# A change to a kernel

A Trainium2 kernel in raw Bass. Each change is traced through the code before it is run; then its result is given, and at the end why.

## The inputs

From the reference program:

~~~python
kernel_name = 'mk_gnn_preln_d2_gnn_r8_868b84'
~~~

The reference program's inputs, by name, type and shape:

~~~text
x: float32 [10000, 64]
src: int32 [160000]
dst: int32 [160000]
edge_attr_64: float32 [160000, 64]
L0_gnn_encW: float32 [64, 64]
L0_gnn_encb: float32 [64]
L0_gnn_eencW: float32 [64, 64]
L0_gnn_eencb: float32 [64]
L0_gnn_convW1: float32 [4, 64, 128]
L0_gnn_convb1: float32 [4, 128]
L0_gnn_convLnG: float32 [4, 128]
L0_gnn_convLnB: float32 [4, 128]
L0_gnn_convW2: float32 [4, 128, 64]
L0_gnn_convb2: float32 [4, 64]
L0_gnn_t: float32 [4]
L0_gnn_normG: float32 [4, 64]
L0_gnn_normB: float32 [4, 64]
L0_gnn_linW: float32 [64, 64]
L0_gnn_linb: float32 [64]
L1_gnn_WQ: float32 [64, 64]
L1_gnn_bQ: float32 [64]
L1_gnn_WK: float32 [64, 64]
L1_gnn_bK: float32 [64]
L1_gnn_WE: float32 [64, 64]
L1_gnn_bE: float32 [64]
L1_gnn_WV: float32 [64, 64]
L1_gnn_bV: float32 [64]
~~~

## The kernel

This version passes the check below. Parts that the changes do not touch are left out, as marked.

~~~python
from contextlib import ExitStack
import concourse.bass as bass
from concourse import mybir
N, E, D = 10000, 160000, 64
L, H = 4, 8
P = 128
EP = E // P
T = 25
NCH = EP // T
NPAIR = NCH // 2
NP = 125
NJ = N // NP
G = 8
NG = NJ // G
NGP = NG // 2
W = T + 1
WM = T + 2
HB = 128
HR = -(-N // HB)
BIG = 1.0e30
EPS, LN_EPS = 1e-7, 1e-5
C = 2
GATH = 16 * T
NGATH = 16 * G
INV_SQRT_HD = (D // H) ** -0.5
F32, I32, BF16 = mybir.dt.float32, mybir.dt.int32, mybir.dt.bfloat16
ALU, ACT, AX = mybir.AluOpType, mybir.ActivationFunctionType, mybir.AxisListType
def gnn_kernel(nc, a, out):
    ctx = ExitStack()
    with ctx:
        def sb(name, shape, dt=F32):
            return ctx.enter_context(nc.sbuf_tensor(name, shape, dt))
        def sem(name):
            return ctx.enter_context(nc.semaphore(name))
        def dram(name, shape, dt=F32):
            return nc.dram_tensor(name, shape, dt, kind="Internal").ap()
        def flat(t):
            return t[:, :, :].rearrange("p a b -> p (a b)")
        def groups(t, c):
            return t.rearrange("p (g c) -> p g c", c=c)
        xtab = dram("xtab", (N, D))
# ... lines 42 to 56 left out
        encw = sb("encw", [D + 1, D])
        linw = sb("linw", [D + 1, D])
        kvqw = sb("kvqw", [D + 1, 3 * D])
        w1 = sb("w1", [D + 1, L * 2 * D])
        w1m = sb("w1m", [D + 1, L])
        w2 = sb("w2", [2 * D, L * D])
        b2 = sb("b2", [1, L * D])
        lng = sb("lng", [2 * D, L])
        lnb = sb("lnb", [2 * D, L])
        tcol = sb("tcol", [P, L])
        ng = sb("ng", [NP, L * D])
        nb = sb("nb", [NP, L * D])
        ones1 = sb("ones1", [1, P])
        epscol = sb("epscol", [P, 1])
        attr = [sb(f"attr{s}", [D + 1, T * P]) for s in range(2)]
        idx = [sb(f"idx{s}", [P, T], I32) for s in range(2)]
        kvg = [sb(f"kvg{s}", [P, T, 2 * D]) for s in range(2)]
        rows = [sb(f"rows{s}", [P, T, 2 * D]) for s in range(2)]
        zbuf = sb("zbuf", [P, D, T])
# ... lines 76 to 109 left out
        nd = [kvg[s][0:NP, 0:G, :] for s in range(2)]
        xold = [groups(flat(rows[s])[0:NP, 0:G * D], D) for s in range(2)]
        xnew = [groups(flat(rows[s])[0:NP, G * D:2 * G * D], D) for s in range(2)]
        kvq = [groups(flat(rows[s])[0:NP, 2 * G * D:5 * G * D], 3 * D) for s in range(2)]
        recd = groups(flat(zbuf)[0:NP, 0:G * D], D)
        h0 = groups(flat(zbuf)[0:NP, G * D:2 * G * D], D)
        h0T = sb("h0T", [D + 1, G * P])
        sqb = groups(flat(mbuf[0])[0:NP, 0:2 * G * D], 2 * D)
        hn = groups(flat(mbuf[1])[0:NP, 0:2 * G * D], 2 * D)
        hrT = flat(wbuf)[:, 0:G * P]
        lnx = groups(flat(dscan)[0:NP, 0:G * D], D)
        lnsq = groups(flat(dscan)[0:NP, G * D:2 * G * D], D)
        ss, std, rstd = (sb(n, [NP, G]) for n in ("ss", "std", "rstd"))
        mu, ss2, std2, rstd2 = (sb(n, [NP, G]) for n in ("mu", "ss2", "std2", "rstd2"))
        PS = ctx.enter_context(nc.psum_tensor("PS", [P, 4096], F32))
        ea = [PS[:, s * 2048:s * 2048 + T * D].rearrange("p (t c) -> p t c", c=D) for s in range(2)]
        psT = PS[0:D, 0:G * P].rearrange("p (g c) -> p g c", c=P)
        psH = PS[0:NP, 1024:2048].rearrange("p (g c) -> p g c", c=2 * D)
        psN = PS[:, 2048:3072].rearrange("p (g c) -> p g c", c=P)
        psX = PS[0:NP, 3072:3072 + G * D].rearrange("p (g c) -> p g c", c=D)
# ... lines 130 to 172 left out
        x3 = x_res[:, :].rearrange("p (j c) -> p j c", c=D)
# ... lines 174 to 176 left out
        dp_in, zero_done, onehots, hist, passT, offs = (sem(n) for n in "dp_in zero_done onehots hist passT offs".split())
# ... lines 178 to 181 left out
        ea_done, z_done, m_done, l_done, flag_done = (sem(n) for n in "ea_done z_done m_done l_done flag_done".split())
        s_done, w_done, hadd_done, hred_done, hmax_done, cs_done = (
            sem(n) for n in "s_done w_done hadd_done hred_done hmax_done cs_done".split())
        er_done, fr_done, e_done, f_done = (sem(n) for n in "er_done fr_done e_done f_done".split())
        me_done, d_done, n_done, cd_done, cn_done, rows_done = (
            sem(n) for n in "me_done d_done n_done cd_done cn_done rows_done".split())
        reset_done = sem("reset_done")
        tail_done, br_pe, br_dve, br_act = (sem(n) for n in "tail_done br_pe br_dve br_act".split())
        head_in, head_out = sem("head_in"), sem("head_out")
        nidx_in = [sem(f"nidx_in{s}") for s in range(2)]
        nd_in = [sem(f"nd_in{s}") for s in range(2)]
        xold_in = [sem(f"xold_in{s}") for s in range(2)]
        xnew_out = [sem(f"xnew_out{s}") for s in range(2)]
        rec_done, agg_done, h0_done, h0T_done, h0c_done, hw1_done, sq_done, ss_done, std_done, rstd_done = (
            sem(n) for n in "rec_done agg_done h0_done h0T_done h0c_done hw1_done sq_done ss_done std_done rstd_done".split())
        hn_done, hnT_done, hr_done, hw2_done, xadd_done = (
            sem(n) for n in "hn_done hnT_done hr_done hw2_done xadd_done".split())
        ln_dve, ln_std, aff_done, xnew_done = (sem(n) for n in "ln_dve ln_std aff_done xnew_done".split())
        p_ln, p_std, p_h, p_hT, p_hc, p_x, p_new = (
            sem(n) for n in "p_ln p_std p_h p_hT p_hc p_x p_new".split())
        p_out = [sem(f"p_out{s}") for s in range(2)]
        q_in = [sem(f"q_in{s}") for s in range(2)]
        q_free = sem("q_free")
        q_out = [sem(f"q_out{s}") for s in range(2)]
# ... lines 206 to 210 left out
        keep_done, qv_done, qsc_done, qc_done, kq_done, sr_done, c1_done, c2_done, ex_done, msg_done, ssc_done, sc_done, ro_done = (
            sem(n) for n in ("keep_done qv_done qsc_done qc_done kq_done sr_done c1_done c2_done ex_done msg_done "
                             "ssc_done sc_done ro_done").split())
# ... lines 214 to 218 left out
        o_done = sem("o_done")
        LNK = 7
        BRK = 13
        NW = 20
        block = ctx.enter_context(nc.Block())
        held = {e: sem(f"held_{e}") for e in ("sp", "pool", "act", "pe", "dve")}
        def hold(eng, name):
            eng.sem_inc(held[name], 1)
        @block.sync
        def _(sp):
            sp.dma_start(dst_i, dst_v).then_inc(dst_in, 16)
            sp.dma_start(x_res[:, :], x_v.rearrange("p j c -> p (j c)")).then_inc(x_in, 16)
            loads = [
# ... lines 232 to 235 left out
                (kvqw[0:D, 0:D], a["WK"]), (kvqw[D:D + 1, 0:D], a["bK"].unsqueeze(0)),
                (kvqw[0:D, D:2 * D], a["WV"]), (kvqw[D:D + 1, D:2 * D], a["bV"].unsqueeze(0)),
                (kvqw[0:D, 2 * D:3 * D], a["WQ"]), (kvqw[D:D + 1, 2 * D:3 * D], a["bQ"].unsqueeze(0)),
                (w1[0:D, :].rearrange("k (l n) -> k l n", l=L), a["convW1"].rearrange("l k n -> k l n")),
                (w1[D:D + 1, :], a["convb1"].rearrange("l n -> (l n)").unsqueeze(0)),
                (w2[:, :].rearrange("k (l n) -> k l n", l=L), a["convW2"].rearrange("l k n -> k l n")),
                (b2[:, :], a["convb2"].rearrange("l n -> (l n)").unsqueeze(0)),
                (lng[:, :], a["convLnG_T"]), (lnb[:, :], a["convLnB_T"]),
            ]
            assert len(loads) == NW
            for dst, src in loads:
                sp.dma_start(dst, src).then_inc(w_in, 16)
            sp.dma_start(tcol[:, :], a["t"].partition_broadcast(P)).then_inc(w_in, 16)
            for dst, src in ((ng, a["normG"]), (nb, a["normB"])):
                sp.dma_start(dst[:, 0:(L - 1) * D], src[1:L, :].rearrange("l c -> (l c)").partition_broadcast(NP)).then_inc(w_in, 16)
                sp.dma_start(dst[:, (L - 1) * D:], src[0, :].partition_broadcast(NP)).then_inc(w_in, 16)
            sp.wait_ge(dve_pro, 1)
            sp.dma_start(dprev[1:P, :], dst_v[0:P - 1, EP - 1:EP], allow_slow_non_contiguous=True).then_inc(dp_in, 16)
            sp.wait_ge(dve_pro, 2)
            sp.dma_start(ndrows[E:E + 1, :], nrow).then_inc(const_out, 16)
# ... lines 256 to 259 left out
            with sp.Fori(0, NGP) as i:
                for s in range(2):
                    q = sp.snap(i * 2 + s)
                    sp.wait_ge(p_new, q + 1)
                    sp.dma_start(xtab_v[:, bass.ds(q * G, G), :], xnew[s]).then_inc(p_out[s], 16)
            sp.wait_ge(dve_pro, 5)
            sp.dma_start(cnttab, cntbuf).then_inc(cnt_out, 16)
# ... lines 267 to 271 left out
            sp.wait_ge(tab_out, 32)
            def load_chunk(c, g, u, s):
                sp.wait_ge(ea_done, g + 1)
                sp.dma_start(attr[s][0:D, :], attrT[:, c, :]).then_inc(attr_in[s], 16)
                sp.wait_ge(z_done, g + 1)
                sp.dma_start(idx[s][:, :], src_v[:, bass.ds(c * T, T)]).then_inc(idx_in[s], 16)
            def load_group(layer, j, s):
                u = sp.snap(layer * NGP + j)
                sp.wait_ge(h0_done, u * 2 + s + 1)
                sp.dma_start(nidx[s][:, :], endtab[:, bass.ds((j * 2 + s) * G, G)]).then_inc(nidx_in[s], 16)
                sp.dma_start(xold[s], xtab_v[:, bass.ds((j * 2 + s) * G, G), :]).then_inc(xold_in[s], 16)
            def store_group(layer, j, s):
                sp.wait_ge(xnew_done, layer * NG + j * 2 + s + 1)
                sp.dma_start(xtab_v[:, bass.ds((j * 2 + s) * G, G), :], xnew[s]).then_inc(xnew_out[s], 16)
            with sp.Fori(0, L) as layer:
                with sp.Fori(0, NPAIR) as i:
                    for s in range(2):
                        c = sp.snap(i * 2 + s)
                        load_chunk(c, sp.snap(layer * NCH + c), sp.snap(layer * NPAIR + i), s)
                for s in range(2):
                    sp.wait_ge(stored[s], layer * (16 * NPAIR) + 16 * (NPAIR + 1))
                for s in range(2):
                    load_group(layer, 0, s)
                with sp.Fori(0, NGP - 1) as j:
                    for s in range(2):
                        store_group(layer, j, s)
                        load_group(layer, j + 1, s)
                for s in range(2):
                    store_group(layer, NGP - 1, s)
            with sp.Fori(0, NGP) as i:
                for s in range(2):
                    q = sp.snap(i * 2 + s)
                    sp.wait_ge(q_kc, q + 1)
                    for n in range(2):
                        sp.wait_ge(xnew_out[n], 16 * (L * NGP + 1))
                    sp.dma_start(xold[s], xtab_v[:, bass.ds(q * G, G), :]).then_inc(q_in[s], 16)
                    sp.dma_start(xnew[s], x_v[:, bass.ds(q * G, G), :]).then_inc(q_in[s], 16)
                    sp.wait_ge(q_free, q + 1)
                    hold(sp, "sp")
                    sp.dma_start(nidx[s][:, :], starttab[:, bass.ds(q * G, G)]).then_inc(q_in[s], 16)
            for s in range(2):
                sp.wait_ge(q_sc[s], NGP * NGATH)
                sp.wait_ge(q_out[s], NGP * 32 + 32)
            with sp.Fori(0, NPAIR) as i:
                for s in range(2):
# ... lines 317 to 320 left out
            for s in range(2):
                sp.wait_ge(ms_out[s], 16 * (NPAIR + 1))
            def load_out(j, s):
                sp.wait_ge(o_done, j * 2 + s + 1)
                sp.dma_start(nidx[s][:, :], endtab[:, bass.ds((j * 2 + s) * G, G)]).then_inc(o_idx[s], 16)
            def store_out(j, s):
                sp.wait_ge(o_done, j * 2 + s + 1 + C)
                sp.dma_start(out_v[:, bass.ds((j * 2 + s) * G, G), :], xnew[s]).then_inc(o_out[s], 16)
# ... lines 329 to 427 left out
        def _(act):
# ... lines 429 to 438 left out
            def flags_and_logits(c, g, s, layer):
                act.wait_ge(s_done, g + C)
                act.activation(flagx[:, :, 1:T + 1],
                               start_f[:, bass.ds(c * T + 1, T)].unsqueeze(1).to_broadcast([P, D, T]),
                               ACT.Copy, scale=-BIG).then_inc(flag_done, 1)
                act.wait_ge(m_done, g + 1 + C)
                act.wait_ge(cs_done, g + C)
                hold(act, "act")
                act.activation(lbuf[:, :, 1:T + 1], mbuf[s][:, :, :], ACT.Copy, scale=tcol[:, bass.ds(layer, 1)]).then_inc(l_done, 1)
            def exponentials(g):
                act.wait_ge(w_done, g + 1 + C)
                act.wait_ge(cn_done, g + C)
                act.activation(ebuf[:, :, 1:W], wbuf[:, :, :], ACT.Relu, scale=-1.0).then_inc(er_done, 1)
                act.activation(fbuf[:, :, 1:W], wbuf[:, :, :], ACT.Relu).then_inc(fr_done, 1)
                act.wait_ge(er_done, g + 1 + C)
                act.activation(ebuf[:, :, 1:W], ebuf[:, :, 1:W], ACT.Exp, scale=-1.0).then_inc(e_done, 1)
                act.wait_ge(fr_done, g + 1 + C)
                act.activation(fbuf[:, :, 1:W], fbuf[:, :, 1:W], ACT.Exp, scale=-1.0).then_inc(f_done, 1)
            def store_rows(c, g, u, s):
                act.wait_ge(n_done, g + 1 + C)
                act.wait_ge(stored[s], u * 16 + 16)
                act.activation(rows[s][:, :, 0:D].rearrange("p t c -> p c t"), nscan[:, :, 1:W], ACT.Copy)
                act.activation(rows[s][:, :, D:2 * D].rearrange("p t c -> p c t"), dscan[:, :, 1:W], ACT.Copy).then_inc(rows_done, 1)
                act.wait_ge(rows_done, g + 1 + C)
                act.dma_start(nd_v[:, bass.ds(c * T, T), :], rows[s][:, :, :]).then_inc(stored[s], 16)
            with act.Fori(0, L) as layer:
                g0 = act.snap(layer * NCH)
                u0 = act.snap(layer * NPAIR)
                act.wait_ge(reset_done, layer + 1)
                flags_and_logits(0, g0, 0, layer)
                exponentials(g0)
# ... lines 470 to 479 left out
                store_rows(NCH - 1, g0 + (NCH - 1), u0 + (NPAIR - 1), 1)
                act.activation(tailr[:, :, :], smax[:, :, T].unsqueeze(1).to_broadcast([P, 2, D]), ACT.Copy).then_inc(tail_done, 1)
                act.wait_ge(br_dve, layer * BRK + 4)
                act.activation(g12[:, :, :], g12[:, :, :], ACT.Exp).then_inc(br_act, 1)
                act.wait_ge(br_dve, layer * BRK + 10)
                act.activation(ab[:, :, :], ab[:, :, :], ACT.Exp).then_inc(br_act, 1)
                with act.Fori(0, NG) as j:
                    q = act.snap(layer * NG + j)
                    act.wait_ge(h0T_done, q + 1)
                    act.activation(h0T[0:D, :].rearrange("p (g c) -> p g c", c=P)[:, :, 0:NP], psT[:, :, 0:NP], ACT.Copy).then_inc(h0c_done, 1)
                    act.wait_ge(hw1_done, q + 1)
                    act.activation(sqb, psH, ACT.Square).then_inc(sq_done, 1)
                    act.wait_ge(ss_done, q + 1)
                    act.activation(std[:, :], ss[:, :], ACT.Sqrt, bias=epscol[0:NP, :], scale=1.0 / (2 * D)).then_inc(std_done, 1)
                    act.wait_ge(hnT_done, q + 1)
                    act.activation(hrT.rearrange("p (g c) -> p g c", c=P)[:, :, 0:NP], psN[:, :, 0:NP], ACT.Relu,
                                   bias=lnb[:, bass.ds(layer, 1)], scale=lng[:, bass.ds(layer, 1)]).then_inc(hr_done, 1)
                    act.wait_ge(ln_dve, q * LNK + 5)
                    act.activation(std2[:, :], ss2[:, :], ACT.Sqrt, bias=epscol[0:NP, :], scale=1.0 / D).then_inc(ln_std, 1)
            for s in range(2):
                act.sem_inc(q_out[s], 32)
            with act.Fori(0, NGP) as i:
                for s in range(2):
                    q = act.snap(i * 2 + s)
                    act.wait_ge(q_hT, q + 1)
                    act.activation(h0T[0:D, :].rearrange("p (g c) -> p g c", c=P)[:, :, 0:NP], psT[:, :, 0:NP], ACT.Copy).then_inc(q_hc, 1)
                    act.wait_ge(q_ln, q * LNK + 5)
                    act.activation(std2[:, :], ss2[:, :], ACT.Sqrt, bias=epscol[0:NP, :], scale=1.0 / D).then_inc(q_std, 1)
                    act.wait_ge(q_h2T, q + 1)
                    act.activation(h0T[0:D, :].rearrange("p (g c) -> p g c", c=P)[:, :, 0:NP], psT[:, :, 0:NP], ACT.Copy).then_inc(q_h2c, 1)
                    act.wait_ge(q_kvq, q + 1)
                    act.wait_ge(q_out[s], i * 32 + 32)
                    act.wait_ge(q_free, q + 1)
                    act.activation(kvq[s], psK[:, :, 0:3 * D], ACT.Copy).then_inc(q_kc, 1)
                    act.wait_ge(q_kc, q + 1 + C)
                    act.dma_start(kvtab_v[:, bass.ds(q * G, G), :], kvq[s][:, :, 0:2 * D]).then_inc(q_out[s], 16)
                    act.dma_start(qtab_v[:, bass.ds(q * G, G), :], kvq[s][:, :, 2 * D:3 * D]).then_inc(q_out[s], 16)
            act.wait_ge(a_reset, 1)
            with act.Fori(0, NPAIR) as i:
                for s in range(2):
                    c = act.snap(i * 2 + s)
                    act.wait_ge(ssc_done, c + C)
                    act.activation(keepx[:, :, 1:W], start_f[:, bass.ds(c * T, T)].unsqueeze(1).to_broadcast([P, D, T]),
                                   ACT.Copy, bias=1.0, scale=-1.0).then_inc(keep_done, 1)
# ... lines 524 to 534 left out
        def _(pe):
            pe.sem_inc(ea_done, C)
            pe.sem_inc(hist, C)
            def transposes(out, rows_, last):
                hold(pe, "pe")
                for k in range(G):
                    ins = pe.transpose(out[:, k, 0:NP], rows_[:, k, :], ident[0:NP, 0:NP])
                ins.then_inc(last, 1)
# ... lines 543 to 555 left out
            with pe.Fori(0, NPAIR) as i:
                for s in range(2):
                    pe.wait_ge(onehots, i * 2 + s + 1 + C)
                    for k in range(T):
                        ins = pe.matmul(psHist, oh_hi[s][:, k, :], oh_lo[s][:, k, :], start=False, stop=False)
                    ins.then_inc(hist, 1)
            pe.matmul(psHist, zero_b[:, 0:HR], zero_b, start=False, stop=True).then_inc(hist, 1)
            pe.wait_ge(dve_pro, 6)
            pe.matmul(psOff, tri[0:NP, 0:NP], cum[:, NJ - 1:NJ], start=True, stop=True).then_inc(offs, 1)
            def edge_terms(g, u, s, weight):
                pe.wait_ge(attr_in[s], u * 16 + 16)
                pe.wait_ge(z_done, g + 1)
                for k in range(T):
                    ins = pe.matmul(ea[s][:, k, :], attr[s][:, k * P:(k + 1) * P], weight[:, :], start=True, stop=True)
                ins.then_inc(ea_done, 1)
            pe.wait_ge(dve_pro, 8)
            with pe.Fori(0, L) as layer:
# ... lines 573 to 576 left out
                pe.wait_ge(cn_done, layer * NCH + NCH + C)
                pe.transpose(psA, tailr[:, :, :].rearrange("p a c -> p (a c)"), ident[:, :])
                pe.transpose(psB, rows[1][:, T - 1, :], ident[:, :]).then_inc(br_pe, 1)
                pe.wait_ge(br_dve, layer * BRK + 6)
                pe.transpose(psA2, rsc[:, 0:P], ident[:, :])
                pe.transpose(psB2, xsc[:, 0:P], ident[:, :]).then_inc(br_pe, 1)
                with pe.Fori(0, NG) as j:
                    q = pe.snap(layer * NG + j)
                    pe.wait_ge(h0_done, q + 1 + C)
                    transposes(psT, h0, h0T_done)
                    pe.wait_ge(h0c_done, q + 1)
                    for k in range(G):
                        ins = pe.matmul(psH[:, k, :], h0T[:, k * P:k * P + NP], w1[:, bass.ds(layer * (2 * D), 2 * D)], start=True, stop=True)
                    ins.then_inc(hw1_done, 1)
                    pe.wait_ge(hn_done, q + 1)
                    transposes(psN, hn, hnT_done)
                    pe.wait_ge(hr_done, q + 1)
                    for k in range(G):
                        pe.matmul(psX[:, k, :], hrT[:, k * P:k * P + NP], w2[:, bass.ds(layer * D, D)], start=True, stop=False)
                        ins = pe.matmul(psX[:, k, :], ones1[:, 0:NP], b2[:, bass.ds(layer * D, D)], start=False, stop=True)
                    ins.then_inc(hw2_done, 1)
                pe.wait_ge(xadd_done, layer * NG + NG)
            with pe.Fori(0, NGP) as i:
                for s in range(2):
                    q = pe.snap(i * 2 + s)
                    pe.wait_ge(q_in[s], i * 48 + 48)
                    transposes(psT, xold[s], q_hT)
                    pe.wait_ge(q_hc, q + 1)
                    for k in range(G):
                        ins = pe.matmul(psX[:, k, :], h0T[:, k * P:k * P + NP], linw[:, :], start=True, stop=True)
                    ins.then_inc(q_lin, 1)
                    pe.wait_ge(q_h, q + 1)
                    transposes(psT, h0, q_h2T)
                    pe.wait_ge(q_h2c, q + 1)
                    pe.wait_ge(q_kc, q + C)
                    for k in range(G):
                        ins = pe.matmul(psK[:, k, 0:3 * D], h0T[:, k * P:k * P + NP], kvqw[:, :], start=True, stop=True)
                    ins.then_inc(q_kvq, 1)
            pe.wait_ge(q_kc, NG + C)
            with pe.Fori(0, NPAIR) as i:
                for s in range(2):
                    edge_terms(pe.snap(i * 2 + (s + L * NCH)), pe.snap(i + L * NPAIR), s, wew)
            pe.wait_ge(ro_done, NCH + C)
            pe.transpose(psA[0:D, :], msout[1][:, T - 1, :], ident[:, :]).then_inc(b_pe, 1)
            pe.wait_ge(b_dve, 1)
            pe.transpose(psB2[:, 0:D], xsc[0:D, 0:P], ident[0:D, 0:D]).then_inc(b_pe, 1)
        @block.vector
        def _(v):
            for x in (z_done, m_done, s_done, w_done, cs_done, me_done, d_done, n_done, cd_done, cn_done,
                      h0_done, onehots, msg_done, qsc_done, ssc_done, o_done):
                v.sem_inc(x, C)
            for s in range(2):
                v.sem_inc(xnew_out[s], 16)
                v.sem_inc(o_out[s], 16)
                v.sem_inc(p_out[s], 16)
            chain = sem("dve_chain")
            count = [0, 0]
            def link(ins):
                count[0] += 1
                ins.then_inc(chain, 1)
                v.wait_ge(chain, count[0])
            def signal(ins):
                count[1] += 1
                ins.then_inc(dve_pro, 1)
                v.wait_ge(dve_pro, count[1])
            signal(v.memset(dprev, -1))
            v.memset(nrow[:, 0:D], 0.0)
            signal(v.memset(nrow[:, D:2 * D], 1.0))
            signal(v.memset(mebuf[:, :, :], 0.0))
            for s in range(2):
                v.memset(attr[s][D:D + 1, :], 1.0)
            v.memset(h0T[:, :], 1.0)
            v.memset(ones1[:, :], 1.0)
            v.memset(rsc[:, 0:1], -BIG)
            v.memset(xsc[:, 0:1], 0.0)
            link(v.memset(epscol[:, :], LN_EPS))
            v.wait_ge(w_in, 16 * (NW + 5))
            w1v = w1[:, :].rearrange("k (l n) -> k l n", l=L)
            link(v.tensor_reduce(w1m[:, :], w1v, AX.X, ALU.add))
            link(v.tensor_scalar(w1m[:, :], w1m[:, :], 1.0 / (2 * D), None, ALU.mult))
            link(v.tensor_tensor(w1v, w1v, w1m[:, :].unsqueeze(2).to_broadcast([D + 1, L, 2 * D]), ALU.subtract))
            def layer_norm(x, q, steps, std_sem):
                hold(v, "dve")
                v.tensor_reduce(mu[:, :], x, AX.X, ALU.add).then_inc(steps, 1)
                v.wait_ge(steps, q * LNK + 1)
                v.tensor_scalar(mu[:, :], mu[:, :], 1.0 / D, None, ALU.mult).then_inc(steps, 1)
                v.wait_ge(steps, q * LNK + 2)
                v.tensor_tensor(lnx, x, mu[:, :].unsqueeze(2).to_broadcast([NP, G, D]), ALU.subtract).then_inc(steps, 1)
                v.wait_ge(steps, q * LNK + 3)
                v.tensor_tensor(lnsq, lnx, lnx, ALU.mult).then_inc(steps, 1)
                v.wait_ge(steps, q * LNK + 4)
                v.tensor_reduce(ss2[:, :], lnsq, AX.X, ALU.add).then_inc(steps, 1)
                v.wait_ge(std_sem, q + 1)
                v.reciprocal(rstd2[:, :], std2[:, :]).then_inc(steps, 1)
                v.wait_ge(steps, q * LNK + 6)
                v.tensor_tensor(lnx, lnx, rstd2[:, :].unsqueeze(2).to_broadcast([NP, G, D]), ALU.mult).then_inc(steps, 1)
                v.wait_ge(steps, q * LNK + 7)
            v.wait_ge(x_in, 16)
            with v.Fori(0, NGP) as i:
                for s in range(2):
                    q = v.snap(i * 2 + s)
                    layer_norm(x3[:, bass.ds(q * G, G), :], q, p_ln, p_std)
                    v.tensor_scalar(h0, lnx, 0.0, None, ALU.max).then_inc(p_h, 1)
                    v.wait_ge(p_x, q + 1)
                    v.wait_ge(p_out[s], i * 16 + 16)
# ... lines 682 to 745 left out
            def message(c, g, u, s):
                v.wait_ge(gathered[s], u * GATH + GATH)
                v.wait_ge(ea_done, g + 1 + C)
                v.wait_ge(cs_done, g + C)
                v.tensor_tensor(zbuf[:, :, :], ea[s].rearrange("p t c -> p c t"), xg[s].rearrange("p t c -> p c t"),
                                ALU.add).then_inc(z_done, 1)
                v.wait_ge(z_done, g + 1 + C)
                v.tensor_scalar(mbuf[s][:, :, :], zbuf[:, :, :], 0.0, EPS, ALU.max, ALU.add).then_inc(m_done, 1)
            def maximum(c, g, s):
                v.wait_ge(l_done, g + 1 + C)
                v.wait_ge(cs_done, g + C)
                v.tensor_tensor_scan(flat(smax), flat(lbuf), flat(flagx), -BIG, ALU.max, ALU.add).then_inc(s_done, 1)
                v.wait_ge(s_done, g + 1 + C)
                v.wait_ge(f_done, g + C)
                v.tensor_tensor(wbuf[:, :, :], lbuf[:, :, 1:T + 1], smax[:, :, 0:T], ALU.subtract).then_inc(w_done, 1)
                v.tensor_tensor(zbuf[:, :, :], lbuf[:, :, 1:T + 1],
                                headneg[:, bass.ds(c * T, T)].unsqueeze(1).to_broadcast([P, D, T]), ALU.add).then_inc(hadd_done, 1)
                v.wait_ge(hadd_done, g + 1)
                v.tensor_reduce(headr2[:, :], zbuf[:, :, :], AX.X, ALU.max).then_inc(hred_done, 1)
                v.wait_ge(hred_done, g + 1)
                v.tensor_tensor(headr[:, :], headr[:, :], headr2[:, :], ALU.max).then_inc(hmax_done, 1)
                v.wait_ge(hmax_done, g + 1)
                v.tensor_copy(lbuf[:, :, 0], smax[:, :, T]).then_inc(cs_done, 1)
            def sums(g, s):
                v.wait_ge(f_done, g + 1 + C)
                v.wait_ge(cn_done, g + C)
                v.tensor_tensor(mebuf[:, :, 1:W], mbuf[s][:, :, :], ebuf[:, :, 1:W], ALU.mult).then_inc(me_done, 1)
                v.wait_ge(rows_done, g + C)
                v.tensor_tensor_scan(flat(dscan), flat(fbuf), flat(ebuf), 0.0, ALU.mult, ALU.add).then_inc(d_done, 1)
                v.wait_ge(me_done, g + 1 + C)
                v.tensor_tensor_scan(flat(nscan), flat(fbuf), flat(mebuf), 0.0, ALU.mult, ALU.add).then_inc(n_done, 1)
                v.wait_ge(d_done, g + 1 + C)
                v.tensor_copy(ebuf[:, :, 0], dscan[:, :, T]).then_inc(cd_done, 1)
                v.wait_ge(n_done, g + 1 + C)
                v.tensor_copy(mebuf[:, :, 0], nscan[:, :, T]).then_inc(cn_done, 1)
            with v.Fori(0, L) as layer:
                g0 = v.snap(layer * NCH)
                u0 = v.snap(layer * NPAIR)
                v.memset(lbuf[:, :, 0:1], -BIG)
                v.memset(ebuf[:, :, 0:1], 0.0)
                v.memset(mebuf[:, :, 0:1], 0.0)
                v.memset(headr[:, :], -BIG).then_inc(reset_done, 1)
                v.wait_ge(reset_done, layer + 1)
                message(0, g0, u0, 0)
                maximum(0, g0, 0)
                with v.Fori(0, NPAIR - 1) as i:
                    for s in range(2):
                        c = v.snap(i * 2 + s)
                        g = v.snap(g0 + c)
                        message(c + 1, g + 1, u0 + i + s, 1 - s)
# ... lines 796 to 801 left out
                step = [0]
                def bridge(ins):
                    step[0] += 1
                    ins.then_inc(br_dve, 1)
                    v.wait_ge(br_dve, layer * BRK + step[0])
                v.wait_ge(br_pe, layer * 2 + 1)
# ... lines 808 to 821 left out
                bridge(v.tensor_tensor(nd2[0], nd2[1], ab[:, 0, :].unsqueeze(1).to_broadcast([P, 2, D]), ALU.mult))
                v.wait_ge(head_in, layer * 16 + 16)
                bridge(v.tensor_tensor(nd2[2], nd2[2], ab[:, 1, :].unsqueeze(1).to_broadcast([P, 2, D]), ALU.mult))
                bridge(v.tensor_tensor(fixed[:, :], fixed[:, :], headnd[:, :], ALU.add))
                assert step[0] == BRK
                hold(v, "dve")
                with v.Fori(0, NGP) as j:
                    for s in range(2):
                        q = v.snap(layer * NG + j * 2 + s)
                        u = v.snap(layer * NGP + j)
                        grp = bass.ds((j * 2 + s) * G, G)
                        v.wait_ge(nd_in[s], u * NGATH + NGATH)
                        v.reciprocal(recd, nd[s][:, :, D:2 * D]).then_inc(rec_done, 1)
                        v.wait_ge(rec_done, q + 1)
                        v.tensor_tensor(recd, recd, nd[s][:, :, 0:D], ALU.mult).then_inc(agg_done, 1)
                        v.wait_ge(agg_done, q + 1)
                        v.wait_ge(xold_in[s], u * 16 + 16)
                        v.tensor_tensor(h0, recd, xold[s], ALU.add).then_inc(h0_done, 1)
                        v.wait_ge(sq_done, q + 1)
                        v.tensor_reduce(ss[:, :], sqb, AX.X, ALU.add).then_inc(ss_done, 1)
                        v.wait_ge(std_done, q + 1)
                        v.reciprocal(rstd[:, :], std[:, :]).then_inc(rstd_done, 1)
                        v.wait_ge(rstd_done, q + 1)
                        v.tensor_tensor(hn, psH, rstd[:, :].unsqueeze(2).to_broadcast([NP, G, 2 * D]), ALU.mult).then_inc(hn_done, 1)
                        v.wait_ge(hw2_done, q + 1)
                        v.tensor_tensor(x3[:, grp, :], x3[:, grp, :], psX, ALU.add).then_inc(xadd_done, 1)
                        v.wait_ge(xadd_done, q + 1)
                        layer_norm(x3[:, grp, :], q, ln_dve, ln_std)
                        v.tensor_tensor(lnx, lnx, ng[:, bass.ds(layer * D, D)].unsqueeze(1).to_broadcast([NP, G, D]), ALU.mult).then_inc(aff_done, 1)
                        v.wait_ge(aff_done, q * 2 + 1)
                        v.tensor_tensor(lnx, lnx, nb[:, bass.ds(layer * D, D)].unsqueeze(1).to_broadcast([NP, G, D]), ALU.add).then_inc(aff_done, 1)
                        v.wait_ge(aff_done, q * 2 + 2)
                        v.wait_ge(xnew_out[s], u * 16 + 16)
                        v.tensor_scalar(xnew[s], lnx, 0.0, None, ALU.max).then_inc(xnew_done, 1)
                        v.wait_ge(xnew_done, q + 1)
            with v.Fori(0, NGP) as i:
                for s in range(2):
                    q = v.snap(i * 2 + s)
                    grp = bass.ds(q * G, G)
                    v.wait_ge(q_lin, q + 1)
                    v.wait_ge(q_in[s], i * 48 + 48)
                    v.tensor_tensor(x3[:, grp, :], psX, xnew[s], ALU.add).then_inc(q_x1, 1)
                    v.wait_ge(q_x1, q + 1)
                    layer_norm(x3[:, grp, :], q, q_ln, q_std)
                    v.tensor_scalar(h0, lnx, 0.0, None, ALU.max).then_inc(q_h, 1)
                    v.wait_ge(q_h, q + 1)
            v.wait_ge(qhead_in, 16)
            v.wait_ge(q_kc, NG + C)
            v.memset(keepx[:, :, 0:1], 0.0)
            v.tensor_copy(ebuf[:, :, 0], qhead[:, :])
# ... lines 872 to 915 left out
def kernel(x, src, dst, edge_attr_64, **w):
# ... lines 917 to 920 left out
    ins = {"x": x, "src": src, "dst": dst,
           "attrT": np.asarray(edge_attr_64).reshape(P, EP, D).transpose(2, 1, 0).reshape(D, E),
           "convLnG_T": w["L0_gnn_convLnG"].T, "convLnB_T": w["L0_gnn_convLnB"].T}
    for n in ("encW", "encb", "eencW", "eencb", "convW1", "convb1", "convW2", "convb2", "t", "normG", "normB", "linW", "linb"):
        ins[n] = w["L0_gnn_" + n]
    for n in ("WQ", "bQ", "WK", "bK", "WE", "bE", "WV", "bV"):
        ins[n] = w["L1_gnn_" + n]
    nc = bacc.Bacc("TRN2", target_bir_lowering=False, num_devices=1)
    arrays, aps = {}, {}
    for n, v in ins.items():
        v = np.ascontiguousarray(v)
        arrays["in_" + n] = v
        aps[n] = nc.dram_tensor("in_" + n, v.shape, mybir.dt.from_np(v.dtype), kind="ExternalInput").ap()
    out = nc.dram_tensor("out", (N, D), F32, kind="ExternalOutput").ap()
# ... lines 935 to 938 left out
~~~

## The check

Each version is built for the chip and then run in the instruction-level simulator with its race detector on. The run must end, and the outputs must be finite and agree with the reference within bounds. A version can fail by a data race, a semaphore race, a deadlock, NaN or inf, wrong values, a read of memory that it has not written, or a refusal by the build. The simulator fills memory that was never written with NaN and refuses most reads of bytes that still belong to an earlier tile.

## Change 1, to the kernel above

~~~diff
--- before.py
+++ after.py
@@ -60,13 +60,14 @@
         w1 = sb("w1", [D + 1, L * 2 * D])
         w1m = sb("w1m", [D + 1, L])
         w2 = sb("w2", [2 * D, L * D])
-        b2 = sb("b2", [1, L * D])
+        b2 = sb("b2", [NP, L * D])
+        w2m = sb("w2m", [2 * D, L])
+        b2m = sb("b2m", [NP, L])
         lng = sb("lng", [2 * D, L])
         lnb = sb("lnb", [2 * D, L])
         tcol = sb("tcol", [P, L])
         ng = sb("ng", [NP, L * D])
         nb = sb("nb", [NP, L * D])
-        ones1 = sb("ones1", [1, P])
         epscol = sb("epscol", [P, 1])
         attr = [sb(f"attr{s}", [D + 1, T * P]) for s in range(2)]
         idx = [sb(f"idx{s}", [P, T], I32) for s in range(2)]
@@ -185,7 +186,7 @@
         er_done, fr_done, e_done, f_done = (sem(n) for n in "er_done fr_done e_done f_done".split())
         me_done, d_done, n_done, cd_done, cn_done, rows_done = (
             sem(n) for n in "me_done d_done n_done cd_done cn_done rows_done".split())
-        reset_done = sem("reset_done")
+        reset_done, bias_done = sem("reset_done"), sem("bias_done")
         tail_done, br_pe, br_dve, br_act = (sem(n) for n in "tail_done br_pe br_dve br_act".split())
         head_in, head_out = sem("head_in"), sem("head_out")
         nidx_in = [sem(f"nidx_in{s}") for s in range(2)]
@@ -196,7 +197,8 @@
             sem(n) for n in "rec_done agg_done h0_done h0T_done h0c_done hw1_done sq_done ss_done std_done rstd_done".split())
         hn_done, hnT_done, hr_done, hw2_done, xadd_done = (
             sem(n) for n in "hn_done hnT_done hr_done hw2_done xadd_done".split())
-        ln_dve, ln_std, aff_done, xnew_done = (sem(n) for n in "ln_dve ln_std aff_done xnew_done".split())
+        sq2_done, ss2_done, std2_done, rstd2_done, aff_done, xnew_done = (
+            sem(n) for n in "sq2_done ss2_done std2_done rstd2_done aff_done xnew_done".split())
         p_ln, p_std, p_h, p_hT, p_hc, p_x, p_new = (
             sem(n) for n in "p_ln p_std p_h p_hT p_hc p_x p_new".split())
         p_out = [sem(f"p_out{s}") for s in range(2)]
@@ -239,7 +241,7 @@
                 (w1[0:D, :].rearrange("k (l n) -> k l n", l=L), a["convW1"].rearrange("l k n -> k l n")),
                 (w1[D:D + 1, :], a["convb1"].rearrange("l n -> (l n)").unsqueeze(0)),
                 (w2[:, :].rearrange("k (l n) -> k l n", l=L), a["convW2"].rearrange("l k n -> k l n")),
-                (b2[:, :], a["convb2"].rearrange("l n -> (l n)").unsqueeze(0)),
+                (b2[:, :], a["convb2"].rearrange("l n -> (l n)").partition_broadcast(NP)),
                 (lng[:, :], a["convLnG_T"]), (lnb[:, :], a["convLnB_T"]),
             ]
             assert len(loads) == NW
@@ -290,14 +292,17 @@
                         load_chunk(c, sp.snap(layer * NCH + c), sp.snap(layer * NPAIR + i), s)
                 for s in range(2):
                     sp.wait_ge(stored[s], layer * (16 * NPAIR) + 16 * (NPAIR + 1))
-                for s in range(2):
-                    load_group(layer, 0, s)
-                with sp.Fori(0, NGP - 1) as j:
-                    for s in range(2):
-                        store_group(layer, j, s)
-                        load_group(layer, j + 1, s)
-                for s in range(2):
-                    store_group(layer, NGP - 1, s)
+                for j in range(3):
+                    load_group(layer, j // 2, j % 2)
+                load_group(layer, 1, 1)
+                store_group(layer, 0, 0)
+                with sp.Fori(2, NGP) as j:
+                    load_group(layer, j, 0)
+                    store_group(layer, j - 2, 1)
+                    load_group(layer, j, 1)
+                    store_group(layer, j - 1, 0)
+                for j in range(NG - 3, NG):
+                    store_group(layer, j // 2, j % 2)
             with sp.Fori(0, NGP) as i:
                 for s in range(2):
                     q = sp.snap(i * 2 + s)
@@ -483,19 +488,54 @@
                 act.activation(g12[:, :, :], g12[:, :, :], ACT.Exp).then_inc(br_act, 1)
                 act.wait_ge(br_dve, layer * BRK + 10)
                 act.activation(ab[:, :, :], ab[:, :, :], ACT.Exp).then_inc(br_act, 1)
-                with act.Fori(0, NG) as j:
-                    q = act.snap(layer * NG + j)
+                def transposed(q):
                     act.wait_ge(h0T_done, q + 1)
                     act.activation(h0T[0:D, :].rearrange("p (g c) -> p g c", c=P)[:, :, 0:NP], psT[:, :, 0:NP], ACT.Copy).then_inc(h0c_done, 1)
+                def squares(q):
                     act.wait_ge(hw1_done, q + 1)
                     act.activation(sqb, psH, ACT.Square).then_inc(sq_done, 1)
                     act.wait_ge(ss_done, q + 1)
                     act.activation(std[:, :], ss[:, :], ACT.Sqrt, bias=epscol[0:NP, :], scale=1.0 / (2 * D)).then_inc(std_done, 1)
+                def normed():
+                    for k in range(G):
+                        ins = act.activation(hn[:, k, :], psH[:, k, :], ACT.Copy, scale=rstd[:, k:k + 1])
+                    ins.then_inc(hn_done, 1)
+                def hidden(q):
                     act.wait_ge(hnT_done, q + 1)
+                    hold(act, "act")
                     act.activation(hrT.rearrange("p (g c) -> p g c", c=P)[:, :, 0:NP], psN[:, :, 0:NP], ACT.Relu,
                                    bias=lnb[:, bass.ds(layer, 1)], scale=lng[:, bass.ds(layer, 1)]).then_inc(hr_done, 1)
-                    act.wait_ge(ln_dve, q * LNK + 5)
-                    act.activation(std2[:, :], ss2[:, :], ACT.Sqrt, bias=epscol[0:NP, :], scale=1.0 / D).then_inc(ln_std, 1)
+                def residual_squares(j, q):
+                    act.wait_ge(xadd_done, q + 1 + C)
+                    hold(act, "act")
+                    act.activation(lnsq, x3[:, bass.ds(j * G, G), :], ACT.Square).then_inc(sq2_done, 1)
+                def residual_std(q):
+                    act.wait_ge(ss2_done, q + 1)
+                    act.activation(std2[:, :], ss2[:, :], ACT.Sqrt, bias=epscol[0:NP, :], scale=1.0 / D).then_inc(std2_done, 1)
+                q0 = act.snap(layer * NG)
+                transposed(q0)
+                squares(q0)
+                transposed(q0 + 1)
+                act.wait_ge(rstd_done, q0 + 1)
+                normed()
+                hidden(q0)
+                with act.Fori(1, NG - 1) as j:
+                    q = act.snap(q0 + j)
+                    squares(q)
+                    transposed(q + 1)
+                    act.wait_ge(rstd_done, q + 1)
+                    normed()
+                    residual_squares(j - 1, q - 1)
+                    hidden(q)
+                    residual_std(q - 1)
+                squares(q0 + (NG - 1))
+                act.wait_ge(rstd_done, q0 + NG)
+                normed()
+                residual_squares(NG - 2, q0 + (NG - 2))
+                hidden(q0 + (NG - 1))
+                residual_std(q0 + (NG - 2))
+                residual_squares(NG - 1, q0 + (NG - 1))
+                residual_std(q0 + (NG - 1))
             for s in range(2):
                 act.sem_inc(q_out[s], 32)
             with act.Fori(0, NGP) as i:
@@ -580,22 +620,40 @@
                 pe.wait_ge(br_dve, layer * BRK + 6)
                 pe.transpose(psA2, rsc[:, 0:P], ident[:, :])
                 pe.transpose(psB2, xsc[:, 0:P], ident[:, :]).then_inc(br_pe, 1)
-                with pe.Fori(0, NG) as j:
-                    q = pe.snap(layer * NG + j)
+                def sums_T(q):
                     pe.wait_ge(h0_done, q + 1 + C)
                     transposes(psT, h0, h0T_done)
+                def times_w1(q):
                     pe.wait_ge(h0c_done, q + 1)
                     for k in range(G):
                         ins = pe.matmul(psH[:, k, :], h0T[:, k * P:k * P + NP], w1[:, bass.ds(layer * (2 * D), 2 * D)], start=True, stop=True)
                     ins.then_inc(hw1_done, 1)
+                def hidden_T(q):
                     pe.wait_ge(hn_done, q + 1)
                     transposes(psN, hn, hnT_done)
+                def times_w2(q):
                     pe.wait_ge(hr_done, q + 1)
+                    pe.wait_ge(xadd_done, q + C)
+                    hold(pe, "pe")
                     for k in range(G):
-                        pe.matmul(psX[:, k, :], hrT[:, k * P:k * P + NP], w2[:, bass.ds(layer * D, D)], start=True, stop=False)
-                        ins = pe.matmul(psX[:, k, :], ones1[:, 0:NP], b2[:, bass.ds(layer * D, D)], start=False, stop=True)
+                        ins = pe.matmul(psX[:, k, :], hrT[:, k * P:k * P + NP], w2[:, bass.ds(layer * D, D)], start=True, stop=True)
                     ins.then_inc(hw2_done, 1)
-                pe.wait_ge(xadd_done, layer * NG + NG)
+                q0 = pe.snap(layer * NG)
+                sums_T(q0)
+                times_w1(q0)
+                sums_T(q0 + 1)
+                hidden_T(q0)
+                with pe.Fori(1, NG - 1) as j:
+                    q = pe.snap(q0 + j)
+                    times_w1(q)
+                    sums_T(q + 1)
+                    times_w2(q - 1)
+                    hidden_T(q)
+                times_w1(q0 + (NG - 1))
+                times_w2(q0 + (NG - 2))
+                hidden_T(q0 + (NG - 1))
+                times_w2(q0 + (NG - 1))
+                pe.wait_ge(xadd_done, layer * NG + NG + C)
             with pe.Fori(0, NGP) as i:
                 for s in range(2):
                     q = pe.snap(i * 2 + s)
@@ -623,7 +681,7 @@
         @block.vector
         def _(v):
             for x in (z_done, m_done, s_done, w_done, cs_done, me_done, d_done, n_done, cd_done, cn_done,
-                      h0_done, onehots, msg_done, qsc_done, ssc_done, o_done):
+                      h0_done, xadd_done, onehots, msg_done, qsc_done, ssc_done, o_done):
                 v.sem_inc(x, C)
             for s in range(2):
                 v.sem_inc(xnew_out[s], 16)
@@ -646,15 +704,15 @@
             for s in range(2):
                 v.memset(attr[s][D:D + 1, :], 1.0)
             v.memset(h0T[:, :], 1.0)
-            v.memset(ones1[:, :], 1.0)
             v.memset(rsc[:, 0:1], -BIG)
             v.memset(xsc[:, 0:1], 0.0)
             link(v.memset(epscol[:, :], LN_EPS))
             v.wait_ge(w_in, 16 * (NW + 5))
-            w1v = w1[:, :].rearrange("k (l n) -> k l n", l=L)
-            link(v.tensor_reduce(w1m[:, :], w1v, AX.X, ALU.add))
-            link(v.tensor_scalar(w1m[:, :], w1m[:, :], 1.0 / (2 * D), None, ALU.mult))
-            link(v.tensor_tensor(w1v, w1v, w1m[:, :].unsqueeze(2).to_broadcast([D + 1, L, 2 * D]), ALU.subtract))
+            for weight, mean, k, n in ((w1, w1m, D + 1, 2 * D), (w2, w2m, 2 * D, D), (b2, b2m, NP, D)):
+                wv = weight[:, :].rearrange("k (l n) -> k l n", l=L)
+                link(v.tensor_reduce(mean[:, :], wv, AX.X, ALU.add))
+                link(v.tensor_scalar(mean[:, :], mean[:, :], 1.0 / n, None, ALU.mult))
+                link(v.tensor_tensor(wv, wv, mean[:, :].unsqueeze(2).to_broadcast([k, L, n]), ALU.subtract))
             def layer_norm(x, q, steps, std_sem):
                 hold(v, "dve")
                 v.tensor_reduce(mu[:, :], x, AX.X, ALU.add).then_inc(steps, 1)
@@ -786,6 +844,8 @@
                 v.memset(mebuf[:, :, 0:1], 0.0)
                 v.memset(headr[:, :], -BIG).then_inc(reset_done, 1)
                 v.wait_ge(reset_done, layer + 1)
+                v.tensor_tensor(x3, x3, b2[:, bass.ds(layer * D, D)].unsqueeze(1).to_broadcast([NP, NJ, D]), ALU.add).then_inc(bias_done, 1)
+                v.wait_ge(bias_done, layer + 1)
                 message(0, g0, u0, 0)
                 maximum(0, g0, 0)
                 with v.Fori(0, NPAIR - 1) as i:
@@ -825,35 +885,76 @@
                 bridge(v.tensor_tensor(fixed[:, :], fixed[:, :], headnd[:, :], ALU.add))
                 assert step[0] == BRK
                 hold(v, "dve")
-                with v.Fori(0, NGP) as j:
-                    for s in range(2):
-                        q = v.snap(layer * NG + j * 2 + s)
-                        u = v.snap(layer * NGP + j)
-                        grp = bass.ds((j * 2 + s) * G, G)
-                        v.wait_ge(nd_in[s], u * NGATH + NGATH)
-                        v.reciprocal(recd, nd[s][:, :, D:2 * D]).then_inc(rec_done, 1)
-                        v.wait_ge(rec_done, q + 1)
-                        v.tensor_tensor(recd, recd, nd[s][:, :, 0:D], ALU.mult).then_inc(agg_done, 1)
-                        v.wait_ge(agg_done, q + 1)
-                        v.wait_ge(xold_in[s], u * 16 + 16)
-                        v.tensor_tensor(h0, recd, xold[s], ALU.add).then_inc(h0_done, 1)
-                        v.wait_ge(sq_done, q + 1)
-                        v.tensor_reduce(ss[:, :], sqb, AX.X, ALU.add).then_inc(ss_done, 1)
-                        v.wait_ge(std_done, q + 1)
-                        v.reciprocal(rstd[:, :], std[:, :]).then_inc(rstd_done, 1)
-                        v.wait_ge(rstd_done, q + 1)
-                        v.tensor_tensor(hn, psH, rstd[:, :].unsqueeze(2).to_broadcast([NP, G, 2 * D]), ALU.mult).then_inc(hn_done, 1)
-                        v.wait_ge(hw2_done, q + 1)
-                        v.tensor_tensor(x3[:, grp, :], x3[:, grp, :], psX, ALU.add).then_inc(xadd_done, 1)
-                        v.wait_ge(xadd_done, q + 1)
-                        layer_norm(x3[:, grp, :], q, ln_dve, ln_std)
-                        v.tensor_tensor(lnx, lnx, ng[:, bass.ds(layer * D, D)].unsqueeze(1).to_broadcast([NP, G, D]), ALU.mult).then_inc(aff_done, 1)
-                        v.wait_ge(aff_done, q * 2 + 1)
-                        v.tensor_tensor(lnx, lnx, nb[:, bass.ds(layer * D, D)].unsqueeze(1).to_broadcast([NP, G, D]), ALU.add).then_inc(aff_done, 1)
-                        v.wait_ge(aff_done, q * 2 + 2)
-                        v.wait_ge(xnew_out[s], u * 16 + 16)
-                        v.tensor_scalar(xnew[s], lnx, 0.0, None, ALU.max).then_inc(xnew_done, 1)
-                        v.wait_ge(xnew_done, q + 1)
+                q0 = v.snap(layer * NG)
+                n0 = v.snap(layer * NGP)
+                def reciprocals(u, s):
+                    v.wait_ge(nd_in[s], u * NGATH + NGATH)
+                    v.reciprocal(recd, nd[s][:, :, D:2 * D]).then_inc(rec_done, 1)
+                def aggregates(q, u, s):
+                    v.wait_ge(rec_done, q + 1)
+                    v.tensor_tensor(recd, recd, nd[s][:, :, 0:D], ALU.mult).then_inc(agg_done, 1)
+                    v.wait_ge(agg_done, q + 1)
+                    v.wait_ge(xold_in[s], u * 16 + 16)
+                    v.tensor_tensor(h0, recd, xold[s], ALU.add).then_inc(h0_done, 1)
+                def deviation(q):
+                    v.wait_ge(sq_done, q + 1)
+                    v.tensor_reduce(ss[:, :], sqb, AX.X, ALU.add).then_inc(ss_done, 1)
+                    v.wait_ge(std_done, q + 1)
+                    v.reciprocal(rstd[:, :], std[:, :]).then_inc(rstd_done, 1)
+                def residual(j, q):
+                    grp = bass.ds(j * G, G)
+                    v.wait_ge(hw2_done, q + 1)
+                    hold(v, "dve")
+                    v.tensor_tensor(x3[:, grp, :], x3[:, grp, :], psX, ALU.add).then_inc(xadd_done, 1)
+                def norm(j, q, u, s):
+                    v.wait_ge(sq2_done, q + 1)
+                    v.tensor_reduce(ss2[:, :], lnsq, AX.X, ALU.add).then_inc(ss2_done, 1)
+                    v.wait_ge(std2_done, q + 1)
+                    v.reciprocal(rstd2[:, :], std2[:, :]).then_inc(rstd2_done, 1)
+                    v.wait_ge(rstd2_done, q + 1)
+                    hold(v, "dve")
+                    v.tensor_tensor(lnx, x3[:, bass.ds(j * G, G), :], rstd2[:, :].unsqueeze(2).to_broadcast([NP, G, D]), ALU.mult).then_inc(aff_done, 1)
+                    v.wait_ge(aff_done, q * 3 + 1)
+                    v.tensor_tensor(lnx, lnx, ng[:, bass.ds(layer * D, D)].unsqueeze(1).to_broadcast([NP, G, D]), ALU.mult).then_inc(aff_done, 1)
+                    v.wait_ge(aff_done, q * 3 + 2)
+                    v.tensor_tensor(lnx, lnx, nb[:, bass.ds(layer * D, D)].unsqueeze(1).to_broadcast([NP, G, D]), ALU.add).then_inc(aff_done, 1)
+                    v.wait_ge(aff_done, q * 3 + 3)
+                    v.wait_ge(xnew_out[s], u * 16 + 16)
+                    v.tensor_scalar(xnew[s], lnx, 0.0, None, ALU.max).then_inc(xnew_done, 1)
+                reciprocals(n0, 0)
+                aggregates(q0, n0, 0)
+                v.wait_ge(h0T_done, q0 + 1)
+                reciprocals(n0, 1)
+                aggregates(q0 + 1, n0, 1)
+                deviation(q0)
+                v.wait_ge(h0T_done, q0 + 2)
+                reciprocals(n0 + 1, 0)
+                aggregates(q0 + 2, n0 + 1, 0)
+                with v.Fori(0, NGP - 2) as i:
+                    for n in range(2):
+                        j = v.snap(i * 2 + (n + 1))
+                        q = v.snap(q0 + j)
+                        u = v.snap(n0 + i)
+                        deviation(q)
+                        v.wait_ge(h0T_done, q + 2)
+                        reciprocals(u + 1 + n, 1 - n)
+                        residual(j - 1, q - 1)
+                        aggregates(q + 2, u + 1 + n, 1 - n)
+                        norm(j - 1, q - 1, u, n)
+                j = NG - 3
+                deviation(q0 + j)
+                v.wait_ge(h0T_done, q0 + (j + 2))
+                reciprocals(n0 + (NGP - 1), 1)
+                residual(j - 1, q0 + (j - 1))
+                aggregates(q0 + (j + 2), n0 + (NGP - 1), 1)
+                norm(j - 1, q0 + (j - 1), n0 + (NGP - 2), 0)
+                for j in (NG - 2, NG - 1):
+                    deviation(q0 + j)
+                    residual(j - 1, q0 + (j - 1))
+                    norm(j - 1, q0 + (j - 1), n0 + (j - 1) // 2, (j - 1) % 2)
+                residual(NG - 1, q0 + (NG - 1))
+                norm(NG - 1, q0 + (NG - 1), n0 + (NGP - 1), 1)
+                v.wait_ge(xnew_done, q0 + NG)
             with v.Fori(0, NGP) as i:
                 for s in range(2):
                     q = v.snap(i * 2 + s)
~~~

### Trace

1. Hunks in order.
 - Buffers: `b2` becomes [125, 256], `w2m` [128, 4] and `b2m` [125, 4] appear, `ones1` goes.
 - Semaphores: `bias_done`, `sq2_done`, `ss2_done`, `std2_done`, `rstd2_done` added; `ln_dve`, `ln_std` removed.
 - SP: `b2` loads by `partition_broadcast(NP)`; the load/store order is skewed.
 - ACT: node loop pipelined; it now writes `hn` from psH and `lnsq` from x3.
 - PE: node loop pipelined; the bias matmul is dropped and a psX wait added.
 - DVE: `xadd_done` seeded with C; w2 and b2 centred; b2 added to x3 per layer; node loop pipelined; the mean step dropped.

2. Space and load counts. [1, 256] already reserved 1 KiB on every partition, so `b2` does not grow. `w2m` and `b2m` add 32 bytes and `ones1` frees 512. The list still has NW = 20 loads, plus tcol and four norm loads: 25, which is `16 * (NW + 5)`. The semaphore total rises by three; the full list is partly left out.

3. Is dropping the mean sound? Centring w2 over its 64 outputs makes every psX row zero-mean; centring b2 does the same for the bias. Norm therefore needs x3 to start zero-mean. Lines 682 to 745 (partly left out) would show what x3 holds after the prologue. The old code formed `x3 + psX` in layer 0 too, the printed norms run 1..3 and then 0, and x is reloaded into `xnew` later, so raw x is evidently not kept in x3. A zeroed x3 fits these lines, though it is not printed. Later x3 is overwritten by `psX + xnew`, so a lost mean matters nowhere else.

4. The prologue chain. Each of the nine centring operations is inside `link`, which waits for its completion. PE starts its layer loop after `dve_pro` 8, beyond the three signals printed before centring, so centred w2 is visible. All 125 partitions of b2 come from the DMA and w_in is awaited.

5. The bias add. It reads and writes all of x3, then waits `bias_done`. Could ACT still be reading x3 from the previous layer? The last reader is `residual_squares(NG - 1)`, and DVE's norm waits `sq2_done`. DVE's own last read is closed by the `aff_done` waits.

6. Constants: NG = 10, NGP = 5. DVE order: agg 0, agg 1, dev 0, agg 2; for j = 1..6: dev j, recip j+2, residual j-1, agg j+2, norm j-1; then j = 7 by hand with group 9; then dev 8, residual 7, norm 7, dev 9, residual 8, norm 8, residual 9, norm 9. With i = 0, n = 0: j = 1, group 3 is u+1 slot 1. With n = 1: group 4 is u+2 slot 0. With i = 2, n = 1: j = 6, group 8 is n0+4 slot 0. Every group occurs once.

7. SP order: load 0, 1, 2, 3, store 0; then load 4, store 1, load 5, store 2; load 6, store 3, load 7, store 4; load 8, store 5, load 9, store 6; stores 7, 8, 9. Load q waits `h0_done` q+1, which with C = 2 means agg q-2. Can store k block a load its norm needs? Norm k follows agg k+3, and load k+3 precedes store k. No cycle. Slot reuse of `nidx` and `xold` follows agg q-2, itself after `nd_in` and `xold_in`. Pool's gather lines are left out.

8. h0, h0T, psT. Agg q waits `h0T_done` for q-1: agg 2 waits q0+2, and trip j waits q+2 before agg j+2. Reusing `recd` is covered too, because PE's transpose followed `h0_done`. PE's `sums_T(q + 1)` follows `times_w1(q)`, which waited `h0c_done`. ACT overwrites h0T for q+1 only after `hw1_done` for q.

9. psH, banks 2 and 3. ACT alone reads it now; does PE overwrite early? `times_w1(j)` follows `hidden_T(j - 1)`, which waits `hn_done` j. Only the eighth `normed` activation increments, and the Trainium skill's PSUM page says ScalarE's queue is strict FIFO, so that is the last of the eight. Copy with an SBUF scale column has a precedent in `scale=tcol[...]`.

10. sqb, ss, std, rstd. ACT waits `ss_done` before the next squares and `rstd_done` before `normed`. DVE rewrites `rstd` for q+1 after `sq_done` q+2, which follows `normed(q)` on ACT. `hn` is rewritten after `hidden(q - 1)` saw `hnT_done`.

11. psN, hrT, psX. `hidden_T(j)` follows `times_w2(j - 1)`, which waited `hr_done`. ACT writes hrT for j after `hnT_done` j+1; the preceding w2 matmuls complete in program order, as the Trainium skill's TensorE page states, and `residual_squares(j - 1)` sits on `xadd_done` besides. psX needs residual q-1 before w2 q: `wait_ge(xadd_done, q + C)` counts exactly q adds after the seed. The final PE wait gained C as well.

12. Residual norm. `residual_squares` waits q+1+C. `lnsq` for q+1 is written after `residual_std(q)` saw `ss2_done`; at the tail the order is squares 8, std 8, squares 9. `std2` for q+1 needs `ss2_done` q+2, issued after `rstd2_done` for q was awaited. `aff_done` counts three per group, matching `q * 3 + 1..3`.

13. The removed per-group `xnew_done` wait. The Relu of norm q reads lnx and norm q+1 rewrites it. In mid-loop, store q on SP waits `xnew_done` and precedes load q+4, which DVE awaits before norm q+1. For norms 6 to 9 no such load remains. There dev 8's reduce is issued after Relu 6, feeds `ss_done`, ACT, and returns as `std_done`; VectorE is a strict FIFO, so its return covers the Relu. Between norms 8 and 9 residual 9 plays that part through `xadd_done` and `sq2_done`. The xnew slot itself keeps `xnew_out[s]`, u*16+16 over a seed of 16.

14. Deadlock, trip j = 1. DVE dev 1 needs squares 1, from w1 1, from hidden_T 0, from normed 0, from dev 0. `h0T_done` q+2 needs sums_T 2, from agg 2, already done. Residual 0 needs w2 0, from hidden 0, already issued by ACT. Norm 0 needs residual squares 0 and then std 0, after hidden 1, which needs hidden_T 1, right behind w2 0. Nothing there waits on norm 0. The last trips shorten the same chain.

15. Layer boundary. mbuf, wbuf, zbuf and dscan return to message work after DVE has seen `hw2_done` and `sq2_done` for group 9, so PE reads and ACT writes of them are over. `xnew_done` is awaited to NG.

16. Forecast. No fault is found in printed lines. The riskiest new access is the lnx rewrite in norm 7 after Relu 6, closed by the `std_done` wait of dev 8. What remains open is the unprinted zeroing of x3, which would give wrong values, and Pool's unseen waits. A pass is expected.

Verdict before the run: it passes the check (chance of passing: 85 in 100).

### Result

The version passed the check.

## Why change 1 passed

A near version deadlocked:

~~~text
DeadlockException: Deadlock detected!
simulate(): machine quiescent with 6 timeline(s) still parked — deadlock:
  Core 0: DVE waits for PL, PL waits for SP, SP waits for DVE.
  The program has branches, so an instruction said to be still to come may never run.
  Core 0: DVE is stuck at I-2781 (Reciprocal, kernel.py:889): nd_in1 (Sem157) is 128 and must be >= 256. PL I-731 (DMACopy, kernel.py:385) adds 16 on each pass of its loop, and PL is stuck in that loop at I-726; 7 more instructions would add to it.
[cut]
~~~

From that version to this one:

~~~diff
--- before.py
+++ after.py
@@ -293,12 +293,15 @@
                 for s in range(2):
                     sp.wait_ge(stored[s], layer * (16 * NPAIR) + 16 * (NPAIR + 1))
-                for s in range(2):
-                    load_group(layer, 0, s)
-                with sp.Fori(0, NGP - 1) as j:
-                    for s in range(2):
-                        load_group(layer, j + 1, s)
-                        store_group(layer, j, s)
-                for s in range(2):
-                    store_group(layer, NGP - 1, s)
+                for j in range(3):
+                    load_group(layer, j // 2, j % 2)
+                load_group(layer, 1, 1)
+                store_group(layer, 0, 0)
+                with sp.Fori(2, NGP) as j:
+                    load_group(layer, j, 0)
+                    store_group(layer, j - 2, 1)
+                    load_group(layer, j, 1)
+                    store_group(layer, j - 1, 0)
+                for j in range(NG - 3, NG):
+                    store_group(layer, j // 2, j % 2)
             with sp.Fori(0, NGP) as i:
                 for s in range(2):
~~~

The place most likely to break is the interleaving of loads and stores on SP's single in-order stream. DVE now issues `norm` for group k only after `reciprocals` and `aggregates` for group k+3, so `store_group` k, which waits on `xnew_done`, can be released only once group k+3 has been gathered.

SP must therefore issue load k+3 before store k. This version does: loads 0, 1, 2, then `load_group(layer, 1, 1)` (group 3), then `store_group(layer, 0, 0)`. In the loop, load 4 precedes store 1 and load 5 precedes store 2.

The near version issued loads 0, 1, 2, store 0, load 3. Store 0 waits for norm 0; DVE reaches norm 0 only after the reciprocal of group 3; that needs Pool's gather of group 3, which needs load 3 behind store 0.

The message fits. `nd_in1` is 128, group 1's gather; group 3 is the second on slot 1 and needs 256. DVE is stuck at a Reciprocal, with PL waiting for SP and SP for DVE. SP's stuck instruction is cut, and Pool's is named only as I-726. That SP waits at store 0 follows from the code: DVE has passed group 2, so load 2 was issued and load 3's own `h0_done` wait is met, which leaves store 0's `xnew_done` as the only wait on DVE before load 3.

The deciding rule comes from the code's issue order and waits; the message confirms the cycle.

The trace in hindsight. The forecast was right. Step 7 decided it: "load k+3 precedes store k" against "norm k follows agg k+3" is exactly the order that the near version broke. Recounted, its SP list, step 6's DVE list and the waits agree with the code. 

Step 3 guessed at a zeroed x3, and step 7 left Pool's gather lines unseen. The pass settles that the values agree with the reference and that these waits do not deadlock in the simulator; it does not print how x3 starts. The FIFO argument of step 13 is not tested on a chip by this pass.

To carry over. When a consumer loop is software-pipelined so that result k comes after input k+d is consumed, check that the in-order queue carrying both loads and stores issues load k+d before the store that waits on result k, including the first and last groups.
